# A change to a kernel

A Trainium2 kernel in Tile for eight cores. Each change is traced through the code before it is run; then its result is given, and at the end why.

## The inputs

From the reference program:

~~~python
kernel_name = 'mk_adaln_d1_jaxref_r8_b2a806'
~~~

The reference program's inputs, by name, type and shape, before any split over the cores:

~~~text
L0_attn_hidden_states: bfloat16 [2, 512, 512]
L0_attn_Wq: bfloat16 [512, 4096]
L0_attn_bq: bfloat16 [4096]
L0_attn_Wk: bfloat16 [512, 1024]
L0_attn_bk: bfloat16 [1024]
L0_attn_Wv: bfloat16 [512, 1024]
L0_attn_bv: bfloat16 [1024]
L0_attn_Wo: bfloat16 [4096, 512]
L0_attn_bo: bfloat16 [512]
L0_ffn_gate_w: bfloat16 [8, 512]
L0_ffn_base_w: bfloat16 [512, 512]
L0_ffn_base_b: bfloat16 [512]
L0_ffn_lora_A: bfloat16 [8, 16, 512]
L0_ffn_lora_B: bfloat16 [8, 512, 16]
L0_c: bfloat16 [2, 512]
L0_wmod: bfloat16 [512, 3072]
~~~

## The kernel

This version passes the check below.

~~~python
import contextlib
import numpy as np
import ml_dtypes
import concourse.bass as bass
import concourse.tile as tile
from concourse import mybir
from concourse.libnrt import (
    PhysicalAddress,
    get_dma_mask_from_physical,
    logical_to_physical_core_id,
)
BF = mybir.dt.bfloat16
F32 = mybir.dt.float32
ACTF = mybir.ActivationFunctionType
ALU = mybir.AluOpType
AX = mybir.AxisListType
ENG = mybir.EngineType
EPS = 1e-5
NH = 8
QS = 128.0 ** -0.5
BIG = 3.0e38
def input_shard_spec():
    hd = ("core_b", "hbm")
    return {
        "L0_attn_hidden_states": ("core_a", None, None),
        "L0_c": ("core_a", None),
        "L0_attn_Wq": (None, hd),
        "L0_attn_bq": (hd,),
        "L0_attn_Wk": (None, hd),
        "L0_attn_bk": (hd,),
        "L0_attn_Wv": (None, hd),
        "L0_attn_bv": (hd,),
        "L0_attn_Wo": (hd, None),
    }
def _tables():
    half = 64
    inv = 1.0 / 10000.0 ** (np.arange(half, dtype=np.float32) / half)
    ang = np.arange(512, dtype=np.float32)[None, :] * inv[:, None].astype(np.float32)
    c, s = np.cos(ang), np.sin(ang)
    bf = ml_dtypes.bfloat16
    ident = np.eye(128, dtype=np.float32)
    mask = np.where(np.arange(128)[None, :] <= np.arange(128)[:, None], 0.0, 1e30)
    cs = np.concatenate([np.concatenate([c, c]), np.concatenate([s, -s])], axis=1)
    mk = np.concatenate([np.zeros((128, 384)), mask], axis=1)
    return ident.astype(bf), cs.astype(bf), mk.astype(bf)
def kernel(tc, ins, outs):
    nc = tc.nc
    x, out = ins["L0_attn_hidden_states"], outs[0]
    ident_np, cs_np, mask_np = _tables()
    ident_d = nc.inline_tensor(ident_np, name="ident_d")
    cs_d = nc.inline_tensor(cs_np, name="cs_d")
    mask_d = nc.inline_tensor(mask_np, name="mask_d")
    with contextlib.ExitStack() as st:
        cst = st.enter_context(tc.sbuf_pool(name="cst", bufs=1))
        wk = st.enter_context(tc.sbuf_pool(name="wk", bufs=3))
        pw = st.enter_context(tc.sbuf_pool(name="pw", bufs=4))
        sm = st.enter_context(tc.sbuf_pool(name="sm", bufs=4))
        pss = st.enter_context(tc.psum_pool(name="pss", bufs=3))
        pst = st.enter_context(tc.psum_pool(name="pst", bufs=2))
        psa = st.enter_context(tc.psum_pool(name="psa", bufs=1))
        cpb = psa.tile([128, 512], F32, name="cpb")
        acc = [psa.tile([128, 2, 256], F32, name=f"acc{n}") for n in range(2)]
        def tp_half():
            return pst.tile([128, 512], BF, name="tp")
        pid = nc.sync.partition_id()
        xt = cst.tile([128, 4, 512], BF, name="xt")
        xi = x[0].rearrange("(i p) d -> p i d", p=128)
        c_rows = cst.tile([4, 128], BF, name="c_rows")
        ident = cst.tile([128, 128], BF, name="ident")
        wm1 = cst.tile([128, 2, 4, 2, 256], BF, name="wm1")
        cs = cst.tile([128, 1024], BF, name="cs")
        maskt = cst.tile([128, 512], BF, name="maskt")
        wkt = cst.tile([128, 4, 256], BF, name="wkt")
        wqt = cst.tile([128, 4, 1024], BF, name="wqt")
        wvt = cst.tile([128, 4, 256], BF, name="wvt")
        b_rows = cst.tile([20, 128], BF, name="b_rows")
        wmod_v = ins["L0_wmod"].rearrange("(k p) n -> p k n", p=128)
        wq_v = ins["L0_attn_Wq"].rearrange("(k p) n -> p k n", p=128)
        nc.sync.dma_start(out=xt[:, 0, :], in_=xi[:, 0])
        nc.scalar.dma_start(out=c_rows[:], in_=ins["L0_c"][0].rearrange("(k p) -> k p", p=128))
        nc.scalar.dma_start(out=ident[:], in_=ident_d[:, :])
        nc.sync.dma_start(out=xt[:, 1, :], in_=xi[:, 1])
        nc.sync.dma_start(out=xt[:, 2:4, :], in_=xi[:, 2:4])
        nc.scalar.dma_start(out=wm1[:, 0, :, 0], in_=wmod_v[:, :, 0:256])
        nc.scalar.dma_start(out=wm1[:, 0, :, 1], in_=wmod_v[:, :, 512:768])
        nc.sync.dma_start(out=wm1[:, 1, :, 0], in_=wmod_v[:, :, 256:512])
        nc.sync.dma_start(out=wm1[:, 1, :, 1], in_=wmod_v[:, :, 768:1024])
        nc.sync.dma_start(out=wkt[:], in_=ins["L0_attn_Wk"].rearrange("(k p) n -> p k n", p=128))
        nc.sync.dma_start(out=wqt[:, :, 0:256], in_=wq_v[:, :, 0:256])
        nc.sync.dma_start(out=cs[:], in_=cs_d[:, :])
        nc.sync.dma_start(out=wvt[:], in_=ins["L0_attn_Wv"].rearrange("(k p) n -> p k n", p=128))
        for name, lo, n in (("L0_attn_bq", 0, 8), ("L0_attn_bk", 8, 2), ("L0_attn_bv", 10, 2),
                            ("L0_attn_bo", 12, 4), ("L0_ffn_base_b", 16, 4)):
            nc.gpsimd.dma_start(out=b_rows[lo:lo + n, :], in_=ins[name].rearrange("(k p) -> k p", p=128))
        nc.gpsimd.dma_start(out=maskt[:], in_=mask_d[:, :])
        nc.sync.dma_start(out=wqt[:, :, 256:1024], in_=wq_v[:, :, 256:1024])
        wm2 = cst.tile([128, 4, 2048], BF, name="wm2")
        nc.sync.dma_start(out=wm2[:], in_=wmod_v[:, :, 1024:3072])
        wot = cst.tile([128, 8, 512], BF, name="wot")
        nc.sync.dma_start(out=wot[:], in_=ins["L0_attn_Wo"].rearrange("(h p) n -> p h n", p=128))
        bw = cst.tile([128, 4, 512], BF, name="bw")
        nc.sync.dma_start(out=bw[:], in_=ins["L0_ffn_base_w"].rearrange("(o p) d -> p o d", p=128))
        la = cst.tile([128, 512], BF, name="la")
        nc.sync.dma_start(out=la[:], in_=ins["L0_ffn_lora_A"].rearrange("e r d -> (e r) d"))
        gw = cst.tile([8, 512], BF, name="gw")
        nc.sync.dma_start(out=gw[:], in_=ins["L0_ffn_gate_w"][:, :])
        lb = cst.tile([128, 4, 8, 16], BF, name="lb")
        for o in range(4):
            nc.sync.dma_start(out=lb[:, o], in_=ins["L0_ffn_lora_B"].rearrange("e (o p) r -> p o e r", p=128)[:, o])
        xo = cst.tile([64, 2, 512], BF, name="xo")
        for g in range(2):
            nc.sync.dma_start(out=xo[:, g, :],
                              in_=x[0, bass.ds((pid % 4) * 64 + (256 if g == 0 else 0), 64), :])
        C, S = cs[:, 0:512], cs[:, 512:1024]
        epst = cst.tile([128, 1], F32, name="epst")
        nc.vector.memset(epst[:], EPS)
        oneb = cst.tile([128, 128], BF, name="oneb")
        nc.vector.memset(oneb[:], 1.0 / 512.0)
        nc.scalar.preload_act_table_set("natural_log_exp_and_others")
        tx = [cst.tile([128, 4, 4, 64], BF, name=f"tx{g}") for g in range(2)]
        rx = [cst.tile([128, 4, 4, 64], BF, name=f"rx{g}") for g in range(2)]
        ysend = [cst.tile([64, 512], BF, name=f"ysend{g}") for g in range(2)]
        yall = [cst.tile([64, 8, 512], BF, name=f"yall{g}") for g in range(2)]
        ms = tc.manual_schedule()
        ms.__enter__()
        mv = cst.tile([128, 4, 2], F32, name="mv")
        rs = cst.tile([128, 4], F32, name="rs")
        silT = cst.tile([128, 4], BF, name="silT")
        xn = cst.tile([128, 4, 512], BF, name="xn")
        hT = cst.tile([128, 4, 512], BF, name="hT")
        def stats(i):
            stt = sm.tile([128, 6], F32, name="stt")
            nc.vector.bn_stats(stt[:], xt[:, i, :])
            nc.vector.bn_aggr(mv[:, i, :], stt[:])
        def rstd(i):
            nc.scalar.activation(rs[:, i:i + 2], mv[:, i:i + 2, 1], ACTF.Ln, bias=epst[:])
            nc.scalar.activation(rs[:, i:i + 2], rs[:, i:i + 2], ACTF.Exp, scale=-0.5)
        def norm(i):
            nc.vector.tensor_scalar(xn[:, i, :], xt[:, i, :], mv[:, i, 0:1], rs[:, i:i + 1],
                                    ALU.subtract, ALU.mult)
        def warm(n):
            for _ in range(n):
                nc.tensor.matmul(cpb[:, 0:128], lhsT=oneb[:], rhs=oneb[:], start=True, stop=True)
        hps = [pss.tile([128, 2, 512], BF, name="ps") for _ in range(2)]
        def xtrans(i):
            for k in range(4):
                nc.tensor.transpose(hps[k % 2][:, k // 2, i * 128:(i + 1) * 128],
                                    xn[:, i, k * 128:(k + 1) * 128], ident[:])
        warm(30)
        cT = tp_half()
        nc.tensor.transpose(cT[:, 0:4], c_rows[:], ident[0:4, 0:4])
        warm(16)
        e_c = sm.tile([128, 4], F32, name="e_c")
        nmr = cst.tile([128, 1], F32, name="nmr")
        nc.scalar.activation(e_c[:], cT[:, 0:4], ACTF.Exp, scale=-1.0)
        stats(0)
        stats(1)
        rstd(0)
        stats(2)
        stats(3)
        rstd(2)
        nc.vector.tensor_scalar_add(e_c[:], e_c[:], 1.0)
        nc.vector.reciprocal(e_c[:], e_c[:])
        nc.vector.tensor_tensor(silT[:], cT[:, 0:4], e_c[:], ALU.mult)
        norm(0)
        nc.vector.scalar_tensor_tensor(nmr[:], mv[:, 2, 0:1], -1.0, rs[:, 2:3], ALU.mult, ALU.mult)
        nc.scalar.activation(xn[:, 2, :], xt[:, 2, :], ACTF.Identity, bias=nmr[:], scale=rs[:, 2:3])
        norm(1)
        norm(3)
        warm(8)
        sac = cst.tile([128, 2, 2, 2], F32, name="sac")
        mods = [pss.tile([128, 4], F32, name="ps"), pst.tile([128, 4], F32, name="tp")]
        def mod1(f):
            for j in range(4):
                for k in range(4):
                    nc.tensor.matmul(mods[f][:, j:j + 1],
                                     lhsT=wm1[:, f, k, j // 2, (j % 2) * 128:(j % 2 + 1) * 128],
                                     rhs=silT[:, k:k + 1], start=(k == 0), stop=(k == 3))
            nc.vector.tensor_copy(sac[:, f, 0], mods[f][:, 0:2])
            nc.vector.tensor_scalar_add(sac[:, f, 1], mods[f][:, 2:4], 1.0)
        def hT_dve(k):
            nc.vector.tensor_scalar(hT[:, k, :], hps[k % 2][:, k // 2, :], sac[:, k // 2, 1, k % 2:k % 2 + 1],
                                    sac[:, k // 2, 0, k % 2:k % 2 + 1], ALU.mult, ALU.add)
        def hT_act(k):
            nc.scalar.activation(hT[:, k, :], hps[k % 2][:, k // 2, :], ACTF.Identity,
                                 bias=sac[:, k // 2, 0, k % 2:k % 2 + 1], scale=sac[:, k // 2, 1, k % 2:k % 2 + 1])
        xtrans(0)
        mod1(0)
        xtrans(1)
        xtrans(3)
        xtrans(2)
        hT_dve(0)
        hT_act(1)
        mod1(1)
        hT_dve(2)
        hT_act(3)
        bp = tp_half()
        nc.tensor.transpose(bp[:, 0:20], b_rows[:], ident[0:20, 0:20])
        bT = cst.tile([128, 20], F32, name="bT")
        nc.vector.tensor_copy(bT[:], bp[:, 0:20])
        bqs = cst.tile([128, 8], F32, name="bqs")
        nc.vector.tensor_scalar_mul(bqs[:], bT[:, 0:8], -QS)
        region = [ms]
        def manual(*engines):
            if region:
                region.pop().__exit__(None, None, None)
            if engines:
                region.append(tc.manual_schedule(engines=set(engines)))
                region[0].__enter__()
        kr = cst.tile([128, 2, 512], BF, name="kr")
        qr = cst.tile([128, NH, 512], BF, name="qr")
        vt = cst.tile([128, 4, 2, 128], BF, name="vt")
        class Rope:
            def __init__(self, dst, ps, bias, scale):
                self.dst, self.ps, self.bias, self.scale = dst, ps, bias, scale
                self.tiles()
            def tiles(self, pool=None):
                self.qb, self.t1, self.t2 = [(pool or wk).tile([128, 512], BF, name=n + "0" * bool(pool))
                                             for n in ("qb", "t1", "t2")]
            def evac(self):
                nc.scalar.activation(self.qb[:], self.ps, ACTF.Identity, bias=self.bias, scale=self.scale)
            def cos(self, e, c=slice(0, 512)):
                e.tensor_tensor(self.t1[:, c], self.qb[:, c], C[:, c], ALU.mult)
            def sin(self, c=slice(0, 512)):
                for d, o in (slice(0, 64), slice(64, 128)), (slice(64, 128), slice(0, 64)):
                    nc.vector.tensor_tensor(self.t2[d, c], self.qb[o, c], S[o, c], ALU.mult)
            def add(self, e, c=slice(0, 512)):
                e.tensor_tensor(self.dst[:, c], self.t1[:, c], self.t2[:, c], ALU.add)
            def steps(self):
                def first():
                    self.evac()
                    self.cos(nc.gpsimd)
                def second():
                    self.sin()
                    self.add(nc.gpsimd)
                return [first, second]
        def proj(wt, col, pool):
            ps = pool.tile([128, 512], F32, name="ps" if pool is pss else "tp")
            for k in range(4):
                nc.tensor.matmul(ps[:], lhsT=wt[:, k, col:col + 128], rhs=hT[:, k, :],
                                 start=(k == 0), stop=(k == 3))
            return ps
        def proj_k(g, pool=pss):
            ps = proj(wkt, g * 128, pool)
            return Rope(kr[:, g, :], ps[:], bT[:, 8 + g:9 + g], 1.0)
        def proj_q(h, pool=pss):
            ps = proj(wqt, h * 128, pool)
            return Rope(qr[:, h, :], ps[:], bqs[:, h:h + 1], -QS)
        def proj_v(i2, pool=pss):
            ps = pool.tile([128, 512], F32, name="ps" if pool is pss else "tp")
            for i in (2 * i2, 2 * i2 + 1):
                for k in range(4):
                    nc.tensor.matmul(ps[:, (i % 2) * 256:(i % 2 + 1) * 256],
                                     lhsT=hT[:, k, i * 128:(i + 1) * 128], rhs=wvt[:, k, :],
                                     start=(k == 0), stop=(k == 3))
            def evac():
                nc.scalar.copy(vt[:, 2 * i2:2 * i2 + 2, :, :], ps[:].rearrange("p (i g n) -> p i g n", i=2, g=2))
            return [evac]
        mdx = cst.tile([128, 16], F32, name="mdx")
        gabo = cst.tile([128, 4], F32, name="gabo")
        gbb = cst.tile([128, 4], F32, name="gbb")
        bwT = cst.tile([128, 4, 512], BF, name="bwT")
        lgT = cst.tile([128, 4, 136], BF, name="lgT")
        lbT = cst.tile([128, 512], BF, name="lbT")
        gbv = cst.tile([128, 4], F32, name="gbv")
        cbs = cst.tile([128, 4, 33], BF, name="cbs")
        nc.gpsimd.memset(cbs[:], 0.0)
        one1 = cst.tile([33, 128], BF, name="one1")
        nc.gpsimd.memset(one1[:], 1.0)
        rowb = cst.tile([33, 512], BF, name="rowb")
        rowg = cst.tile([33, 136], BF, name="rowg")
        ga2 = cst.tile([64, 136], F32, name="ga2")
        mp = cpb[:, 272:288]
        def mod2_mm(part):
            for j in range(part * 4, part * 4 + 4):
                for k in range(4):
                    nc.tensor.matmul(mp[:, j:j + 1], lhsT=wm2[:, k, j * 128:(j + 1) * 128],
                                     rhs=silT[:, k:k + 1], start=(k == 0), stop=(k == 3))
        m2 = cst.tile([128, 16], F32, name="m2")
        gbd = cst.tile([128, 4, 128], BF, name="gbd")
        def mod2():
            sg = sm.tile([128, 16], F32, name="sg")
            ab = sm.tile([128, 16], F32, name="ab")
            e = nc.gpsimd
            e.tensor_scalar(sg[:], m2[:], 0.0, 0.5, ALU.is_ge, ALU.subtract)
            e.tensor_tensor(ab[:], sg[:], m2[:], ALU.mult)
            e.tensor_scalar(ab[:], ab[:], 0.125, 4.0, ALU.max, ALU.mult)
            e.tensor_tensor(mdx[:], ab[:], sg[:], ALU.mult)
            e.tensor_copy(mdx[:, 4:8], m2[:, 4:8])
            e.tensor_scalar_add(mdx[:, 8:12], m2[:, 8:12], 1.0)
            for o in range(4):
                e.tensor_tensor(gbd[:, o, :], ident[:], mdx[:, 12 + o:13 + o].broadcast_to([128, 128]), ALU.mult)
            e.tensor_copy(cbs[:, :, 0], mdx[:, 8:12])
            e.tensor_copy(cbs[:, :, 32], mdx[:, 4:8])
            e.tensor_tensor(gabo[:], mdx[:, 0:4], bT[:, 12:16], ALU.mult)
            e.tensor_tensor(gbb[:], mdx[:, 12:16], bT[:, 16:20], ALU.mult)
        later = []
        def const_bw(k, copy):
            tp = pst.tile([128, 512], F32, name="tp")
            for o in range(4):
                nc.tensor.matmul(tp[:, o * 128:(o + 1) * 128], lhsT=bw[:, o, k * 128:(k + 1) * 128],
                                 rhs=gbd[:, o, :], start=(o == 0), stop=(o == 3))
            later.append(lambda: copy(bwT[:, k, :], tp[:]))
        def const_lora():
            tp = pst.tile([128, 544], BF, name="tp")
            for k in range(4):
                nc.tensor.transpose(tp[:, k * 128:(k + 1) * 128], la[:, k * 128:(k + 1) * 128], ident[:])
                nc.tensor.transpose(tp[:, 512 + k * 8:520 + k * 8], gw[:, k * 128:(k + 1) * 128], ident[0:8, 0:8])
            def rest():
                nc.vector.tensor_copy(lgT[:, :, 0:128], tp[:, 0:512].rearrange("p (k e) -> p k e", k=4))
                nc.vector.tensor_copy(lgT[:, :, 128:136], tp[:, 512:544].rearrange("p (k e) -> p k e", k=4))
            later.append(rest)
        def const_lb():
            tp = pst.tile([128, 512], F32, name="tp")
            for o in range(4):
                nc.tensor.matmul(tp[:, o * 128:(o + 1) * 128], lhsT=lb[:, o].rearrange("p e r -> p (e r)"),
                                 rhs=gbd[:, o, :], start=(o == 0), stop=(o == 3))
            later.append(lambda: nc.scalar.mul(lbT[:], tp[:], 2.0))
        def const_rowg():
            tp = pst.tile([128, 136], F32, name="tp")
            for k in range(4):
                nc.tensor.matmul(tp[0:33, :], lhsT=cbs[:, k, :], rhs=lgT[:, k, :], start=(k == 0), stop=(k == 3))
            later.append(lambda: nc.vector.tensor_copy(rowg[:], tp[0:33, :]))
        def const_rowb():
            tp = pst.tile([128, 512], F32, name="tp")
            for k in range(4):
                nc.tensor.matmul(tp[0:33, :], lhsT=cbs[:, k, :], rhs=bwT[:, k, :], start=(k == 0), stop=(k == 3))
            later.append(lambda: nc.vector.tensor_copy(rowb[:], tp[0:33, :]))
        def const_rep():
            tp = pst.tile([128, 144], F32, name="tp")
            nc.tensor.matmul(tp[0:64, 0:136], lhsT=one1[32:33, 0:64], rhs=rowg[32:33, :], start=True, stop=True)
            for o in range(4):
                nc.tensor.matmul(tp[:, 136 + o:137 + o], lhsT=rowb[32:33, o * 128:(o + 1) * 128],
                                 rhs=one1[32:33, 0:1], start=True, stop=True)
            def rest():
                nc.vector.tensor_copy(ga2[:], tp[0:64, 0:136])
                nc.vector.tensor_tensor(gbv[:], tp[:, 136:140], gbb[:], ALU.add)
            later.append(rest)
        class Unit:
            def __init__(self, h, tiles, grp):
                self.h, self.tiles, self.grp = h, tiles, grp
            def scores(self):
                h, g = self.h, self.h // 4
                n = len(self.tiles)
                self.off = [0] * n
                for a in range(1, n):
                    self.off[a] = self.off[a - 1] + (self.tiles[a - 1] + 1) * 128
                self.tot = self.off[-1] + (self.tiles[-1] + 1) * 128
                self.nm = sm.tile([128, 2], F32, name="nm")
                self.sl = sm.tile([128, 2], F32, name="sl")
                self.pr = pw.tile([128, 512], BF, name="pr")
                self.sp = pss.tile([128, 512], F32, name="ps")
                for a, i in enumerate(self.tiles):
                    L = (i + 1) * 128
                    nc.tensor.matmul(self.sp[:, self.off[a]:self.off[a] + L],
                                     lhsT=qr[:, h, i * 128:(i + 1) * 128], rhs=kr[:, g, 0:L],
                                     start=True, stop=True)
            def rowmax(self, a):
                L = (self.tiles[a] + 1) * 128
                s = self.sp[:, self.off[a]:self.off[a] + L]
                nc.vector.tensor_tensor_reduce(s, s, maskt[:, 512 - L:512], 1.0, BIG, ALU.add, ALU.min,
                                               self.nm[:, a:a + 1])
            def exp(self):
                for a, i in enumerate(self.tiles):
                    p = slice(self.off[a], self.off[a] + (i + 1) * 128)
                    nc.scalar.activation(self.pr[:, p], self.sp[:, p], ACTF.Exp, scale=-1.0,
                                         bias=self.nm[:, a:a + 1], accum_out=self.sl[:, a:a + 1])
            def recip(self):
                n = len(self.tiles)
                nc.vector.reciprocal(self.sl[:, 0:n], self.sl[:, 0:n])
            def norm(self):
                for a, i in enumerate(self.tiles):
                    p = self.pr[:, self.off[a]:self.off[a] + (i + 1) * 128]
                    if i == 0:
                        nc.gpsimd.tensor_tensor(p, p, self.sl[:, a:a + 1].broadcast_to([128, (i + 1) * 128]), ALU.mult)
                    else:
                        nc.vector.tensor_scalar_mul(p, p, self.sl[:, a:a + 1])
            def transp_mm(self):
                self.tp = pst.tile([128, 512], BF, name="tp")
                self.pt = pw.tile([128, 512], BF, name="pt")
                at = [0, 1, 2, 3] if len(self.tiles) == 1 else [1, 2, 0]
                for j in range(self.tot // 128):
                    nc.tensor.transpose(self.tp[:, at[j] * 128:(at[j] + 1) * 128],
                                        self.pr[:, j * 128:(j + 1) * 128], ident[:])
            def transp_evac(self, act=False):
                copy = nc.scalar.copy if act else nc.vector.tensor_copy
                copy(self.pt[:, 0:self.tot], self.tp[:, 0:self.tot])
            def pv(self, extra=False):
                h, g = self.h, self.h // 4
                self.cp = cpb[:, 0:256] if not extra else pss.tile([128, 256], F32, name="ps")[:]
                if len(self.tiles) == 1:
                    i = self.tiles[0]
                    for j in range(i + 1):
                        nc.tensor.matmul(self.cp[:, (i % 2) * 128:(i % 2 + 1) * 128], lhsT=vt[:, j, g, :],
                                         rhs=self.pt[:, j * 128:(j + 1) * 128], start=(j == 0), stop=(j == i))
                else:
                    nc.tensor.matmul(self.cp, lhsT=vt[:, 0, g, :], rhs=self.pt[:, 0:256], start=True, stop=False)
                    nc.tensor.matmul(self.cp[:, 128:256], lhsT=vt[:, 1, g, :], rhs=self.pt[:, 256:384],
                                     start=False, stop=True)
        ctx = {}
        def ctx_evac(u):
            g = u.h // 4
            c = wk.tile([128, 256], BF, name="ctx")
            nc.scalar.activation(c[:], u.cp, ACTF.Identity, bias=bT[:, 10 + g:11 + g])
            ctx[u.h] = c
        def wo(h):
            for n in range(4):
                nc.tensor.matmul(acc[n // 2][:, n % 2, :], lhsT=wot[:, h, n * 128:(n + 1) * 128], rhs=ctx[h][:],
                                 start=(h == 0 and n % 2 == 0), stop=(h == NH - 1 and n % 2 == 1))
        def acc_evac(g):
            for n in range(4):
                src = acc[n // 2][:, n % 2, :].rearrange("p (j t) -> p j t", j=4)
                if n < 2:
                    nc.scalar.activation(tx[g][:, :, n, :], src, ACTF.Copy, scale=mdx[:, n:n + 1])
                else:
                    nc.vector.tensor_scalar_mul(tx[g][:, :, n, :], src, mdx[:, n:n + 1])
        with tc.collective(replica_groups=[list(range(8))], sems=5,
                           shared_outs=[r[:] for r in rx] + [y[:] for y in yall]) as cc:
            def arms():
                for arm in tc.SwitchCoreId([ENG.Pool]):
                    chip = arm.logical - arm.logical % 8
                    yield arm, arm.logical % 8, [
                        logical_to_physical_core_id(chip + r, arm.node_id_4) for r in range(8)]
            def dst_of(arm, phys, ap, sem):
                pa = PhysicalAddress.from_phys(phys, node_id=arm.node_id_4)
                return bass.Dst(ap, rid=pa.rid, pnc=pa.pnc, write_sem=sem.sem)
            def exchange(g):
                for arm, me, phys in arms():
                    b, s = me // 4, me % 4
                    cc.remote_dma_fused([
                        bass.RemoteDMATransfer(
                            dma_engine_mask=0xF << (4 * (s ^ j)), src=tx[g][:, j],
                            dst=dst_of(arm, phys[4 * b + j], rx[g][:, s], cc.sems[g]))
                        for j in range(4)])
                cc.wait_inc(cc.sems[g], 16, acquire=[rx[g][:]])
            def y_sem(g, me):
                return cc.sems[2 + g + (me >= 4 and g)]
            def send_y(g):
                for arm, me, phys in arms():
                    if me:
                        cc.remote_dma_fused([bass.RemoteDMATransfer(
                            dma_engine_mask=get_dma_mask_from_physical(phys[me], phys[0]), src=ysend[g][:],
                            dst=dst_of(arm, phys[0], yall[g][:, me], y_sem(g, me)))])
            def wait_y(g, ranks=range(1, 8)):
                for arm, me, phys in arms():
                    if not me:
                        cc.wait_inc(y_sem(g, ranks[0]), sum(
                            get_dma_mask_from_physical(phys[r], phys[0]).bit_count() for r in ranks),
                            acquire=[yall[g][:, ranks[0]:ranks[-1] + 1]])
            def chain(g):
                xp = pst.tile([128, 4, 64], F32, name="tp")
                for k in range(4):
                    nc.tensor.matmul(xp[:, k, :], lhsT=xo[:, g, k * 128:(k + 1) * 128], rhs=ident[0:64, 0:64],
                                     start=(k == 0), stop=False)
                for s in range(4):
                    nc.tensor.matmul(xp[:].rearrange("p k t -> p (k t)"), lhsT=ident[:],
                                     rhs=rx[g][:, s].rearrange("p k t -> p (k t)"), start=False, stop=(s == 3))
                def bck(ap):
                    return ap.rearrange("p (k o) -> p k o", o=1).broadcast_to([128, 4, 64])
                x1 = sm.tile([128, 4, 64], BF, name="x1")
                nc.vector.tensor_tensor(x1[:], xp[:], bck(gabo[:]), ALU.add)
                sq = sm.tile([128, 4, 64], BF, name="sq")
                nc.vector.tensor_tensor(sq[:], x1[:], x1[:], ALU.mult)
                x1s = sm.tile([128, 4, 64], BF, name="x1s")
                nc.vector.tensor_tensor(x1s[:], x1[:], bck(mdx[:, 8:12]), ALU.mult)
                x1c = sm.tile([128, 4, 64], BF, name="x1c")
                nc.gpsimd.tensor_tensor(x1c[:], x1[:], bck(gbv[:]), ALU.add)
                yield
                stp = pst.tile([128, 128], F32, name="tp")
                for k in range(4):
                    nc.tensor.matmul(stp[0:64, 0:1], lhsT=x1[:, k, :], rhs=oneb[:, 0:1], start=(k == 0), stop=(k == 3))
                for k in range(4):
                    nc.tensor.matmul(stp[0:1, 64:128], lhsT=oneb[:, 0:1], rhs=x1[:, k, :],
                                     start=(k == 0), stop=(k == 3))
                for k in range(4):
                    nc.tensor.matmul(stp[0:64, 1:2], lhsT=sq[:, k, :], rhs=oneb[:, 0:1], start=(k == 0), stop=(k == 3))
                rp = pss.tile([64, 512], F32, name="ps")
                for k in range(4):
                    nc.tensor.matmul(rp[:, k * 128:(k + 1) * 128], lhsT=x1c[:, k, :], rhs=ident[:],
                                     start=(k == 0), stop=(k == 3))
                nm = sm.tile([64, 1], F32, name="nm_")
                nc.vector.tensor_scalar_mul(nm[:], stp[0:64, 0:1], -1.0)
                epm = sm.tile([64, 1], F32, name="epm")
                nc.vector.tensor_scalar(epm[:], stp[0:64, 0:1], nm[:], EPS, ALU.mult, ALU.add)
                rstd = sm.tile([64, 1], F32, name="rstd")
                nc.scalar.activation(rstd[:], stp[0:64, 1:2], ACTF.Ln, bias=epm[:])
                nc.scalar.activation(rstd[:], rstd[:], ACTF.Exp, scale=-0.5)
                nmr_ = sm.tile([1, 64], BF, name="nmr_")
                nc.vector.tensor_scalar_mul(nmr_[:], stp[0:1, 64:128], -1.0)
                rr = sm.tile([64, 512], F32, name="rr")
                nc.scalar.copy(rr[:], rp[:])
                yield
                gp = pss.tile([128, 136], F32, name="ps")
                for k in range(4):
                    nc.tensor.matmul(gp[0:64, :], lhsT=x1s[:, k, :], rhs=lgT[:, k, :], start=(k == 0), stop=False)
                nc.tensor.matmul(gp[0:64, :], lhsT=nmr_[:], rhs=rowg[0:1, :], start=False, stop=True)
                yb = pss.tile([64, 512], F32, name="ps")
                yield
                for k in range(4):
                    nc.tensor.matmul(yb[:], lhsT=x1s[:, k, :], rhs=bwT[:, k, :], start=(k == 0), stop=False)
                nc.tensor.matmul(yb[:], lhsT=nmr_[:], rhs=rowb[0:1, :], start=False, stop=True)
                lg = sm.tile([64, 8], F32, name="lg")
                nc.vector.scalar_tensor_tensor(lg[:], gp[0:64, 128:136], rstd[:], ga2[:, 128:136], ALU.mult, ALU.add)
                low = sm.tile([64, 128], F32, name="low")
                nc.vector.scalar_tensor_tensor(low[:], gp[0:64, 0:128], rstd[:], ga2[:, 0:128], ALU.mult, ALU.add)
                m8 = sm.tile([64, 8], F32, name="m8")
                nc.vector.max(m8[:], lg[:])
                nm1 = sm.tile([64, 1], F32, name="nm1")
                nc.vector.tensor_scalar_mul(nm1[:], m8[:, 0:1], -1.0)
                ex = sm.tile([64, 8], F32, name="ex")
                nc.scalar.activation(ex[:], lg[:], ACTF.Exp, bias=nm1[:])
                def bcr(ap):
                    return ap.rearrange("p (e o) -> p e o", o=1).broadcast_to([64, 8, 16])
                ml = sm.tile([64, 8, 16], F32, name="ml")
                nc.vector.scalar_tensor_tensor(ml[:], bcr(lg[:]), m8[:, 1:2], low[:].rearrange("p (e r) -> p e r", e=8),
                                               ALU.is_ge, ALU.mult)
                lw = sm.tile([64, 8, 16], BF, name="lw")
                nc.vector.tensor_tensor(lw[:], ml[:], bcr(ex[:]), ALU.mult)
                yield
                tp = tp_half()
                nc.tensor.transpose(tp[:, 0:64], lw[:].rearrange("p e r -> p (e r)"), ident[0:64, 0:64])
                lwT = sm.tile([128, 64], BF, name="lwT")
                nc.scalar.copy(lwT[:], tp[:, 0:64])
                wg = sm.tile([64, 8], F32, name="wg")
                ws = sm.tile([64, 1], F32, name="ws")
                nc.vector.scalar_tensor_tensor(wg[:], lg[:], m8[:, 1:2], ex[:], ALU.is_ge, ALU.mult, accum_out=ws[:])
                rb = sm.tile([64, 512], F32, name="rb")
                nc.vector.scalar_tensor_tensor(rb[:], yb[:], rstd[:], rr[:], ALU.mult, ALU.add)
                nc.vector.reciprocal(ws[:], ws[:])
                yield
                yl = pss.tile([64, 512], F32, name="ps")
                nc.tensor.matmul(yl[:], lhsT=lwT[:], rhs=lbT[:], start=True, stop=True)
                nc.vector.scalar_tensor_tensor(ysend[g][:], yl[:], ws[:], rb[:], ALU.mult, ALU.add)
                send_y(g)
            adds = []
            def flush():
                for f in list(adds):
                    f.pop(0)()
                    if not f:
                        adds.remove(f)
            ua = [Unit(h, [i], 0) for h in range(NH) for i in (3, 2)]
            ub = [Unit(h, [1, 0], 1) for h in range(NH)]
            units = ua + ub
            NU = len(units)
            ua = [Unit(h, [i], 0) for h in range(NH) for i in (3, 2)]
            ub = [Unit(h, [1, 0], 1) for h in range(NH)]
            units = ua + ub
            NU = len(units)
            lo, hi = slice(0, 256), slice(256, 512)
            k0 = proj_k(0)
            k0.evac()
            k0.cos(nc.vector)
            k0.sin()
            q0 = proj_q(0)
            q0.tiles(cst)
            q0.evac()
            q0.cos(nc.vector, hi)
            k0.add(nc.vector)
            q0.sin(hi)
            q1 = proj_q(1)
            q1.evac()
            q1.cos(nc.gpsimd)
            q0.add(nc.vector, hi)
            v0 = proj_v(0, pst)
            units[0].scores()
            q1.sin()
            q1.add(nc.gpsimd)
            v0[0]()
            def q0_low():
                q0.cos(nc.gpsimd, lo)
                q0.sin(lo)
                q0.add(nc.gpsimd, lo)
            def consts(t):
                if t == 9:
                    const_lora()
                if 13 <= t < 17:
                    const_bw(t - 13, nc.vector.tensor_copy if t % 2 else nc.scalar.copy)
                if t == 17:
                    const_lb()
                if t == 18:
                    const_rowg()
                if t == 20:
                    const_rowb()
                if t == 22:
                    const_rep()
            def last_of_head(t):
                return 0 <= t < NU and units[t].tiles[0] != 3
            def pv(t, extra=False):
                if 0 <= t < NU:
                    units[t].pv(extra)
                    if last_of_head(t):
                        ctx_evac(units[t])
            def wo_of(t):
                if last_of_head(t):
                    u = units[t]
                    wo(u.h)
                    if u.h == NH - 1:
                        acc_evac(u.grp)
                        exchange(u.grp)
            def loop(t):
                if t + 1 < NU:
                    units[t + 1].scores()
                pv(t - 4)
                if 2 <= t:
                    units[t - 2].transp_mm()
                if t in (1, 3):
                    adds.append(proj_v(1, pst) if t == 1 else proj_k(1, pst).steps())
                if t % 2 == 0 and t // 2 + 2 < NH:
                    adds.append(proj_q(t // 2 + 2, pss if t else pst).steps())
                if t == 13:
                    adds.append([q0_low])
                olds = later[:]
                del later[:]
                consts(t)
                units[t].rowmax(0)
                if 1 <= t:
                    units[t - 1].recip()
                if len(units[t].tiles) == 2:
                    units[t].rowmax(1)
                units[t].exp()
                for f in olds:
                    f()
                if 1 <= t:
                    units[t - 1].norm()
                if 2 <= t:
                    units[t - 2].transp_evac(units[t - 2].tiles == ([2] if t < 10 else [3]))
                flush()
                wo_of(t - 5)
                for part in {4: (0,), 5: (1, 2), 6: (3,)}.get(t, ()):
                    mod2_mm(part)
                if t == 6:
                    later.append(lambda: nc.vector.tensor_copy(m2[:], mp))
                if t == 11:
                    mod2()
            for t in range(NU):
                loop(t)
            manual(ENG.PE, ENG.Pool)
            ch = [chain(0), chain(1)]
            units[23].recip()
            while later:
                later.pop(0)()
            units[23].norm()
            pv(20)
            units[22].transp_mm()
            units[22].transp_evac()
            next(ch[0])
            pv(21, True)
            wo_of(19)
            wo_of(20)
            units[23].transp_mm()
            units[23].transp_evac()
            next(ch[0])
            pv(22)
            wo_of(21)
            pv(23, True)
            next(ch[0])
            wo_of(22)
            wo_of(23)
            next(ch[0])
            next(ch[0])
            warm(4)
            next(ch[0], None)
            manual(ENG.PE, ENG.Pool, ENG.DVE, ENG.Activation)
            warm(4)
            next(ch[1])
            warm(4)
            next(ch[1])
            wait_y(0)
            for _ in ch[1]:
                pass
            wait_y(1, range(1, 4))
            wait_y(1, range(4, 8))
        manual()
        ov = out.rearrange("b (g s p) d -> g p b s d", g=2, p=64)
        for arm in tc.SwitchCoreId([ENG.SP, ENG.Activation]):
            if arm.logical % 8 == 0:
                for g in range(2):
                    o = ov[1 - g]
                    nc.sync.dma_start(out=o[:, 0, 0], in_=ysend[g][:])
                    (nc.scalar if g else nc.sync).dma_start(out=o[:, 0, 1:4], in_=yall[g][:, 1:4])
                    nc.sync.dma_start(out=o[:, 1], in_=yall[g][:, 4:8])
~~~

## The check

Each version is built for the chip and then run in the instruction-level simulator with its race detector on. The run must end, and the outputs must be finite and agree with the reference within bounds. A version can fail by a data race, a semaphore race, a deadlock, NaN or inf, wrong values, a read of memory that it has not written, or a refusal by the build. The simulator fills memory that was never written with NaN and refuses most reads of bytes that still belong to an earlier tile. Tile gives a tile its slot at its first write; tiles of one tag take their slots in the order in which the code first writes them, while other ready work may be reordered; a deadlock over slots is found when the kernel is built.

## Change 1, to the kernel above

~~~diff
--- before.py
+++ after.py
@@ -226,13 +226,13 @@
                     nc.vector.tensor_tensor(self.t2[d, c], self.qb[o, c], S[o, c], ALU.mult)
             def add(self, e, c=slice(0, 512)):
                 e.tensor_tensor(self.dst[:, c], self.t1[:, c], self.t2[:, c], ALU.add)
-            def steps(self):
+            def steps(self, fast=False):
                 def first():
                     self.evac()
                     self.cos(nc.gpsimd)
                 def second():
                     self.sin()
-                    self.add(nc.gpsimd)
+                    self.add(nc.vector if fast else nc.gpsimd)
                 return [first, second]
         def proj(wt, col, pool):
             ps = pool.tile([128, 512], F32, name="ps" if pool is pss else "tp")
@@ -278,22 +278,30 @@
                                      rhs=silT[:, k:k + 1], start=(k == 0), stop=(k == 3))
         m2 = cst.tile([128, 16], F32, name="m2")
         gbd = cst.tile([128, 4, 128], BF, name="gbd")
-        def mod2():
-            sg = sm.tile([128, 16], F32, name="sg")
-            ab = sm.tile([128, 16], F32, name="ab")
-            e = nc.gpsimd
-            e.tensor_scalar(sg[:], m2[:], 0.0, 0.5, ALU.is_ge, ALU.subtract)
-            e.tensor_tensor(ab[:], sg[:], m2[:], ALU.mult)
-            e.tensor_scalar(ab[:], ab[:], 0.125, 4.0, ALU.max, ALU.mult)
-            e.tensor_tensor(mdx[:], ab[:], sg[:], ALU.mult)
-            e.tensor_copy(mdx[:, 4:8], m2[:, 4:8])
-            e.tensor_scalar_add(mdx[:, 8:12], m2[:, 8:12], 1.0)
-            for o in range(4):
-                e.tensor_tensor(gbd[:, o, :], ident[:], mdx[:, 12 + o:13 + o].broadcast_to([128, 128]), ALU.mult)
-            e.tensor_copy(cbs[:, :, 0], mdx[:, 8:12])
-            e.tensor_copy(cbs[:, :, 32], mdx[:, 4:8])
-            e.tensor_tensor(gabo[:], mdx[:, 0:4], bT[:, 12:16], ALU.mult)
-            e.tensor_tensor(gbb[:], mdx[:, 12:16], bT[:, 16:20], ALU.mult)
+        sg = cst.tile([128, 16], F32, name="sg")
+        ab = cst.tile([128, 16], F32, name="ab")
+        def mod2(part):
+            e = nc.vector
+            if part == 0:
+                e.tensor_copy(m2[:], mp)
+            if part == 1:
+                e.tensor_scalar(sg[:], m2[:], 0.0, 0.5, ALU.is_ge, ALU.subtract)
+            if part == 2:
+                e.tensor_tensor(ab[:], sg[:], m2[:], ALU.mult)
+                e.tensor_scalar(ab[:], ab[:], 0.125, 4.0, ALU.max, ALU.mult)
+            if part == 3:
+                e.tensor_tensor(mdx[:], ab[:], sg[:], ALU.mult)
+            if part in (4, 5):
+                for o in (2 * part - 8, 2 * part - 7):
+                    e.tensor_scalar_mul(gbd[:, o, :], ident[:], mdx[:, 12 + o:13 + o])
+            if part == 6:
+                e = nc.gpsimd
+                e.tensor_tensor(gabo[:], mdx[:, 0:4], bT[:, 12:16], ALU.mult)
+                e.tensor_tensor(gbb[:], mdx[:, 12:16], bT[:, 16:20], ALU.mult)
+                e.tensor_copy(mdx[:, 4:8], m2[:, 4:8])
+                e.tensor_scalar_add(mdx[:, 8:12], m2[:, 8:12], 1.0)
+                e.tensor_copy(cbs[:, :, 0], mdx[:, 8:12])
+                e.tensor_copy(cbs[:, :, 32], mdx[:, 4:8])
         later = []
         def const_bw(k, copy):
             tp = pst.tile([128, 512], F32, name="tp")
@@ -606,7 +614,7 @@
                 if t in (1, 3):
                     adds.append(proj_v(1, pst) if t == 1 else proj_k(1, pst).steps())
                 if t % 2 == 0 and t // 2 + 2 < NH:
-                    adds.append(proj_q(t // 2 + 2, pss if t else pst).steps())
+                    adds.append(proj_q(t // 2 + 2, pss if t else pst).steps(t == 10))
                 if t == 13:
                     adds.append([q0_low])
                 olds = later[:]
@@ -628,10 +636,8 @@
                 wo_of(t - 5)
                 for part in {4: (0,), 5: (1, 2), 6: (3,)}.get(t, ()):
                     mod2_mm(part)
-                if t == 6:
-                    later.append(lambda: nc.vector.tensor_copy(m2[:], mp))
-                if t == 11:
-                    mod2()
+                if 6 <= t < 13:
+                    later.append(lambda: mod2(t - 6))
             for t in range(NU):
                 loop(t)
             manual(ENG.PE, ENG.Pool)
~~~

### Trace

1. Hunks in order. (a) `steps(self, fast=False)`: the second step's add goes to `nc.vector` if `fast`; touches `t1`, `t2`, `dst`. (b) `mod2` becomes `mod2(part)` with parts 0 to 6. `sg` and `ab` move from pool `sm` (4 buffers) to `cst` (1 buffer); arithmetic moves to the Vector engine except part 6; `gbd` is formed by `tensor_scalar_mul`; `m2`, `mdx`, `cbs`, `gabo`, `gbb` and PSUM `mp` are touched. (c) Only `t == 10` passes true to `steps`. (d) The `t == 6` copy and the `t == 11` call are replaced by `later.append(lambda: mod2(t - 6))` for t = 6 to 12. No semaphore or PSUM tag changes.

2. Does the lambda see a wrong `t`? The lambda captures `t`, and the calling code is `for t in range(NU): loop(t)`. The captured name is the parameter of `def loop(t)`, so every call has its own cell. At t=6 the entry stays `mod2(0)` although it runs while `loop(7)` executes `for f in olds: f()`. First trip: part 0 runs at t=7. Middle: part 3 is appended at t=9 and runs at t=10. Last: part 6 is appended at t=12 and runs at t=13. `6 <= t < 13` gives exactly parts 0 to 6, and no part is skipped.

3. Are the lists mixed? At t=9, `consts(9)` appends the `rest` of `const_lora` after `olds` was taken, then the end of `loop(9)` appends `mod2(3)`. At t=10 `rest` runs and then part 3. At t=12 only `mod2(6)` is appended. At t=13 `consts(13)` issues `const_bw(0)` and appends its copy, which runs at t=14. The final `while later` loop meets no mod2 part.

4. Is `mp` complete and intact at the copy? `{4: (0,), 5: (1, 2), 6: (3,)}` writes columns 0:4, 4:12, 12:16 by the end of t=6. Part 0, `e.tensor_copy(m2[:], mp)`, runs at t=7. Before it `pv(3)` is issued at t=7, writing `cpb[:, 0:256]` in the same bank. Its `start=True` clears written bits over the bank; the PSUM page of the Trainium skill states that bits and not data are cleared, so columns 272:288 keep their sums. All four k matmuls of each column were issued together, so no group is open. PE and Vector touch one bank, but both are accesses to the one tile `cpb`, and bank-level dependencies serialize them. The old copy also ran at t=7 on Vector, so its place is the same.

5. Does the split keep the arithmetic order? t=7: `m2`. t=8: `sg` from `m2`. t=9: `ab` from `sg`, `m2`, then clamp and scale. t=10: `mdx = ab*sg` for all 16 columns. t=11: `gbd` 0 and 1, since 2*4-8=0 and 2*4-7=1. t=12: `gbd` 2 and 3. t=13: Gpsimd work. Gate columns 0:4 and 12:16 are final from t=10; columns 4:8 and 8:12 hold placeholder products until t=13. In part 6 `gabo` and `gbb` read only 0:4 and 12:16, so moving them ahead of the overwrites is harmless. `cbs` copies follow the two overwrites in program order, and Tile tracks that dependency and emits the wait.

6. Does any reader see placeholder columns or missing `gbd`? `const_bw(0)` at t=13 reads all four `gbd[:, o, :]`, last written at t=12 by Vector; PE gets a traced dependency. `const_lb` at 17 is later. `cbs` is read by `const_rowg` at t=18 and `const_rowb` at t=20, after t=13. `mdx[:, n:n+1]` is read by `acc_evac` at t=20 (`wo_of(15)`), with n below 4. `mdx[:, 8:12]`, `gabo` and `gbv` are read in `chain`, which starts after the loop; `gbb` is read by `const_rep`'s `rest` at the end. Every reader follows its writer in trace order.

7. Are the operands legal? `e.tensor_scalar_mul(gbd[:, o, :], ident[:], mdx[:, 12+o:13+o])` takes bf16 in and out with an fp32 [128,1] scalar; the Vector page of the Trainium skill allows a pointer scalar of its own dtype, converted to fp32. The product with identity is a rounded gate on the diagonal, as before. Part 0 reads PSUM on Vector with one tensor input, which is allowed. Part 6 on Gpsimd reads `mdx`, `bT` and `m2`, all SBUF. All starts are partition 0.

8. Space and tags: `sg` and `ab` are single tiles in `cst`, each first written once (parts 1 and 2); no other `cst` tile carries these names. Four-buffer slots in `sm` vanish, so use falls. `ab` in-place use keeps the same pattern.

9. The fast add. At t=10, 10//2+2 = 7, so head 7 is concerned. `flush` at t=10 runs `first` (evac on Scalar, cos on Gpsimd), and at t=11 `second`: `sin`, then `add(nc.vector)`. `t1` comes from Gpsimd and `t2` from Vector itself; the Vector page warns that same-engine read-after-write is not safe by order, and Tile tracks that dependency and emits the wait. `sin` reads `qb[o]` and `S[o]`, equal start quadrants, so the two-quadrant hang form does not arise; the add's inputs both start at 0. `qr[:, 7, :]` is first read by `scores` of unit 14, issued at t=13, after t=11.

10. Can slots or queues cycle? Vector at t=11 waits for Gpsimd's cos of t=10, which waits on Scalar's evac of t=10 and on a `t1` slot. With three slots, that slot is released by the add three written ropes earlier, already issued. Gpsimd's part 6 at t=13 waits on Vector's `mdx` of t=10. PE at t=13 waits on Vector's t=12 `gbd`, and Vector's work up to there needs only PE work issued earlier: scores for unit 12 at t=11 and transposes at t=12. The data edges point back in trace order, and the sequence of writes to the `tp` slots of `pst` is unaltered. No cycle forms.

11. Weighing. No wait or increment in the collective part moved, and every `mdx` read there is later than part 6. The riskiest new access is `const_bw(0)` reading `gbd[:, 2:4]` one iteration after part 5 writes it; `if 6 <= t < 13` with the per-call `t` places that write at t=12, ahead of `13 <= t < 17`. Nothing found produces a fault, so the forecast is that the version passes.

Verdict before the run: it passes the check (chance of passing: 94 in 100).

### Result

The version passed the check.

## Why change 1 passed

A near version read memory that it had not written, or went out of bounds:

~~~text
concourse.bass_interp.WorkerFailure: Worker process crashed during simulation: 1 (exit code 1), 2 (exit code 1), 3 (exit code 1), 4 (exit code 1), 5 (exit code 1), 6 (exit code 1), 7 (exit code 1), 8 (exit code 1)
Worker 1 raised RuntimeError: Attempt to read data for sbuf tensor gbd_356 (id: 63) accessed memory that's uninitialized
(The other workers' errors are in this exception's `raised`, and on stderr.)
~~~

From that version to this one:

~~~diff
--- before.py
+++ after.py
@@ -289,12 +289,11 @@
             if part == 2:
                 e.tensor_tensor(ab[:], sg[:], m2[:], ALU.mult)
+                e.tensor_scalar(ab[:], ab[:], 0.125, 4.0, ALU.max, ALU.mult)
             if part == 3:
-                e.tensor_scalar(ab[:], ab[:], 0.125, 4.0, ALU.max, ALU.mult)
-            if part == 4:
                 e.tensor_tensor(mdx[:], ab[:], sg[:], ALU.mult)
-            if part in (5, 6):
-                for o in (2 * part - 10, 2 * part - 9):
+            if part in (4, 5):
+                for o in (2 * part - 8, 2 * part - 7):
                     e.tensor_scalar_mul(gbd[:, o, :], ident[:], mdx[:, 12 + o:13 + o])
-            if part == 7:
+            if part == 6:
                 e = nc.gpsimd
                 e.tensor_tensor(gabo[:], mdx[:, 0:4], bT[:, 12:16], ALU.mult)
@@ -638,5 +637,5 @@
                 for part in {4: (0,), 5: (1, 2), 6: (3,)}.get(t, ()):
                     mod2_mm(part)
-                if 6 <= t < 14:
+                if 6 <= t < 13:
                     later.append(lambda: mod2(t - 6))
             for t in range(NU):
~~~

The fragile place is the first read of `gbd`. `const_bw` is called by `consts(t)` when `13 <= t < 17`, and one call multiplies by all four blocks `gbd[:, o, :]`. Inside `loop`, `consts(t)` stands before `for f in olds: f()`, and Tile takes dependencies from the order in which the code traces accesses. A part that runs in the same trip is therefore traced too late: the reader gets no edge to it.

A part p is appended at t = 6 + p and runs at t = 7 + p. With `if part in (4, 5):` and `2 * part - 8`, blocks 0 and 1 are written at t = 11 and blocks 2 and 3 at t = 12, one trip ahead of `const_bw(0)`.

The near version put them in `if part in (5, 6):` with `2 * part - 10`. Blocks 2 and 3 were then written at t = 13, after `consts(13)` had traced its matmuls. Its message, "sbuf tensor gbd_356 ... accessed memory that's uninitialized", names the tensor but not the instruction; the reader is likely `const_bw(0)` at o = 2. Joining the clamp to part 2 moves every later part one trip earlier, and `6 <= t < 13` matches the seven parts. The deciding order is in the code; the message confirms it.

On a chip. No chip run of this version is shown, and a pass in the simulator leaves that open.

The trace in hindsight. Step 6 decided it, with the part times of step 5: `gbd` complete at t = 12, first read at t = 13. It did not state that `consts(t)` precedes the `olds` loop in a trip, which is what makes t = 13 too late.

Step 4 is false in "writing `cpb[:, 0:256]`": unit 3 has tile 2, so `pv(3)` writes columns 0:128; `mp` at 272:288 is untouched either way. Step 10 is false in "transposes at t=12" as a need of Vector: at t = 12 `units[10].tiles` is [3], so `transp_evac` copies on Scalar.

The run settles the doubts of steps 4 and 10 for this build and simulator.

To carry over. When work is split into parts that run from a deferred list, find the trip of the last writer and the trip of the first reader, and check which of the two stands first inside one trip.
